# MLP stage: stores of the modulated input moved from the GpSimd queue to the Sync queue, with the Sync engine's load and store order rewritten

A Trainium2 kernel in raw Bass, reviewed for correctness before it was run.

## The reference

~~~python
import numpy as np
import jax
import jax.numpy as jnp
def _softmax(x, axis=-1):
    return jax.nn.softmax(x, axis=axis)
def _gelu(x):
    return jax.nn.gelu(x, approximate=True)
def _silu(x):
    return jax.nn.silu(x)
def _sigmoid(x):
    return jax.nn.sigmoid(x)
def _layernorm(x, axis=-1, eps=1e-05):
    m = jnp.mean(x, axis=axis, keepdims=True)
    v = jnp.var(x, axis=axis, keepdims=True)
    return (x - m) / jnp.sqrt(v + eps)
def _scatter_add(tgt, idx, src, axis=0):
    return tgt.at[idx].add(src)
def _segment_sum(src, seg, n):
    return jax.ops.segment_sum(src, seg, n)
kernel_name = 'mk_pixart_seq_d1_seqx_r2_af0890'
def setup_inputs(seed: int=0):
    np.random.seed(seed)
    _w = jnp.asarray
    def _rec_inputs():
        import jax
        import jax.numpy as jnp
        _rk = jax.random.key(seed)
        x = -0.0002928 + 1 * jax.random.normal(jax.random.fold_in(_rk, 1), (16, 100, 512), jnp.float32)
        _lenS = 100 - jax.random.randint(jax.random.fold_in(_rk, 7), (16,), 0, max(1, 100 // 4) + 1, jnp.int32)
        _lenS2 = 722 - jax.random.randint(jax.random.fold_in(_rk, 8), (16,), 0, max(1, 722 // 4) + 1, jnp.int32)
        cond_1024 = 0.0061147 + 1.02565 * jax.random.normal(jax.random.fold_in(_rk, 11), (16, 512), jnp.float32)
        _ctx_1024P = jax.random.normal(jax.random.fold_in(_rk, 12), (16, 16, 512), jnp.float32)
        _ctx_1024c = jax.random.dirichlet(jax.random.fold_in(_rk, 512), 0.3 * jnp.ones((16,), jnp.float32), (16, 722))
        _ctx_1024t = jnp.einsum('bsk,bkd->bsd', _ctx_1024c, _ctx_1024P)
        _ctx_1024t = _ctx_1024t * jax.lax.rsqrt(jnp.mean(jnp.square(_ctx_1024t)) + 1e-12) * 0.953939
        ctx_1024 = -0.00265004 + 0.998804 * (_ctx_1024t + 0.3 * jax.random.normal(jax.random.fold_in(_rk, 612), (16, 722, 512), jnp.float32))
        return (x, cond_1024, ctx_1024)
    x, cond_1024, ctx_1024 = _rec_inputs()
    def _L0_xcond_setup():
        import jax, jax.numpy as jnp
        import numpy as np
        LN_EPS = 1e-06
        def _ln(x):
            mu = jnp.mean(x, axis=-1, keepdims=True)
            var = jnp.var(x, axis=-1, keepdims=True)
            return (x - mu) * jax.lax.rsqrt(var + LN_EPS)
        key = jax.random.key(seed)
        H, NH = (512, 16)
        B, N, S = (4, 512, 77)
        MLP = int(H * 4.0)
        ks = jax.random.split(key, 20)
        s = 1.0 / np.sqrt(H)
        return {'x': jax.random.normal(ks[0], (B, N, H), jnp.float32), 'c': jax.random.normal(ks[1], (B, H), jnp.float32), 'context': jax.random.normal(ks[2], (B, S, H), jnp.float32), 'W_mod': jax.random.normal(ks[3], (H, 6 * H), jnp.float32) * s, 'b_mod': jnp.zeros((6 * H,), jnp.float32), 'W_qkv': jax.random.normal(ks[4], (H, 3 * H), jnp.float32) * s, 'b_qkv': jnp.zeros((3 * H,), jnp.float32), 'W_proj': jax.random.normal(ks[5], (H, H), jnp.float32) * s, 'b_proj': jnp.zeros((H,), jnp.float32), 'W_qc': jax.random.normal(ks[6], (H, H), jnp.float32) * s, 'b_qc': jnp.zeros((H,), jnp.float32), 'W_kvc': jax.random.normal(ks[7], (H, 2 * H), jnp.float32) * s, 'b_kvc': jnp.zeros((2 * H,), jnp.float32), 'W_cproj': jax.random.normal(ks[8], (H, H), jnp.float32) * s, 'b_cproj': jnp.zeros((H,), jnp.float32), 'W_mlp1': jax.random.normal(ks[9], (H, MLP), jnp.float32) * s, 'b_mlp1': jnp.zeros((MLP,), jnp.float32), 'W_mlp2': jax.random.normal(ks[10], (MLP, H), jnp.float32) * (1.0 / np.sqrt(MLP)), 'b_mlp2': jnp.zeros((H,), jnp.float32)}
    _L0_xcond_all = _L0_xcond_setup()
    _L0_xcond_in = {k: v for k, v in _L0_xcond_all.items() if k in ('W_mod', 'b_mod', 'W_qkv', 'b_qkv', 'W_proj', 'b_proj', 'W_qc', 'b_qc', 'W_kvc', 'b_kvc', 'W_cproj', 'b_cproj', 'W_mlp1', 'b_mlp1', 'W_mlp2', 'b_mlp2')}
    del _L0_xcond_all
    return {'x': x, 'cond_1024': cond_1024, 'ctx_1024': ctx_1024, 'L0_xcond_W_mod': _L0_xcond_in['W_mod'], 'L0_xcond_b_mod': _L0_xcond_in['b_mod'], 'L0_xcond_W_qkv': _L0_xcond_in['W_qkv'], 'L0_xcond_b_qkv': _L0_xcond_in['b_qkv'], 'L0_xcond_W_proj': _L0_xcond_in['W_proj'], 'L0_xcond_b_proj': _L0_xcond_in['b_proj'], 'L0_xcond_W_qc': _L0_xcond_in['W_qc'], 'L0_xcond_b_qc': _L0_xcond_in['b_qc'], 'L0_xcond_W_kvc': _L0_xcond_in['W_kvc'], 'L0_xcond_b_kvc': _L0_xcond_in['b_kvc'], 'L0_xcond_W_cproj': _L0_xcond_in['W_cproj'], 'L0_xcond_b_cproj': _L0_xcond_in['b_cproj'], 'L0_xcond_W_mlp1': _L0_xcond_in['W_mlp1'], 'L0_xcond_b_mlp1': _L0_xcond_in['b_mlp1'], 'L0_xcond_W_mlp2': _L0_xcond_in['W_mlp2'], 'L0_xcond_b_mlp2': _L0_xcond_in['b_mlp2']}
def reference(x, cond_1024, ctx_1024, L0_xcond_W_mod, L0_xcond_b_mod, L0_xcond_W_qkv, L0_xcond_b_qkv, L0_xcond_W_proj, L0_xcond_b_proj, L0_xcond_W_qc, L0_xcond_b_qc, L0_xcond_W_kvc, L0_xcond_b_kvc, L0_xcond_W_cproj, L0_xcond_b_cproj, L0_xcond_W_mlp1, L0_xcond_b_mlp1, L0_xcond_W_mlp2, L0_xcond_b_mlp2):
    import jax
    import jax.numpy as jnp
    def _L0_xcond_ref(x, c, context, W_mod, b_mod, W_qkv, b_qkv, W_proj, b_proj, W_qc, b_qc, W_kvc, b_kvc, W_cproj, b_cproj, W_mlp1, b_mlp1, W_mlp2, b_mlp2):
        import jax, jax.numpy as jnp
        import numpy as np
        LN_EPS = 1e-06
        def _ln(x):
            mu = jnp.mean(x, axis=-1, keepdims=True)
            var = jnp.var(x, axis=-1, keepdims=True)
            return (x - mu) * jax.lax.rsqrt(var + LN_EPS)
        B, N, H = x.shape
        NH = 16
        hd = H // NH
        scale = hd ** (-0.5)
        c_proj = jax.nn.silu(c) @ W_mod + b_mod
        shift_a, scale_a, gate_a, shift_m, scale_m, gate_m = jnp.split(c_proj, 6, axis=-1)
        def modulate(t, shift, sc):
            return t * (1 + sc[:, None]) + shift[:, None]
        x_norm = modulate(_ln(x), shift_a, scale_a)
        qkv = x_norm @ W_qkv + b_qkv
        q, k, v = jnp.split(qkv, 3, axis=-1)
        q = q.reshape(B, N, NH, hd).transpose(0, 2, 1, 3)
        k = k.reshape(B, N, NH, hd).transpose(0, 2, 1, 3)
        v = v.reshape(B, N, NH, hd).transpose(0, 2, 1, 3)
        attn_w = jax.nn.softmax(jnp.einsum('bhqd,bhkd->bhqk', q, k) * scale, axis=-1)
        attn_out = jnp.einsum('bhqk,bhkd->bhqd', attn_w, v)
        attn_out = attn_out.transpose(0, 2, 1, 3).reshape(B, N, H)
        attn_out = attn_out @ W_proj + b_proj
        x = x + gate_a[:, None] * attn_out
        S = context.shape[1]
        q_c = _ln(x) @ W_qc + b_qc
        kv_c = _ln(context) @ W_kvc + b_kvc
        k_c, v_c = jnp.split(kv_c, 2, axis=-1)
        q_c = q_c.reshape(B, N, NH, hd).transpose(0, 2, 1, 3)
        k_c = k_c.reshape(B, S, NH, hd).transpose(0, 2, 1, 3)
        v_c = v_c.reshape(B, S, NH, hd).transpose(0, 2, 1, 3)
        c_attn_w = jax.nn.softmax(jnp.einsum('bhqd,bhsd->bhqs', q_c, k_c) * scale, axis=-1)
        c_attn_out = jnp.einsum('bhqs,bhsd->bhqd', c_attn_w, v_c)
        c_attn_out = c_attn_out.transpose(0, 2, 1, 3).reshape(B, N, H)
        c_attn_out = c_attn_out @ W_cproj + b_cproj
        x = x + c_attn_out
        x_norm2 = modulate(_ln(x), shift_m, scale_m)
        h = jax.nn.gelu(x_norm2 @ W_mlp1 + b_mlp1)
        h = h @ W_mlp2 + b_mlp2
        x = x + gate_m[:, None] * h
        return x
    x = _L0_xcond_ref(x, cond_1024, ctx_1024, L0_xcond_W_mod, L0_xcond_b_mod, L0_xcond_W_qkv, L0_xcond_b_qkv, L0_xcond_W_proj, L0_xcond_b_proj, L0_xcond_W_qc, L0_xcond_b_qc, L0_xcond_W_kvc, L0_xcond_b_kvc, L0_xcond_W_cproj, L0_xcond_b_cproj, L0_xcond_W_mlp1, L0_xcond_b_mlp1, L0_xcond_W_mlp2, L0_xcond_b_mlp2)
    return x
_drawn_inputs = setup_inputs
def setup_inputs(seed=0):
    import zlib
    import numpy as np
    out = dict(_drawn_inputs(seed))
    spreads = {'L0_xcond_b_mod': (0.0, 0.1),
     'L0_xcond_b_qkv': (0.0, 0.1),
     'L0_xcond_b_proj': (0.0, 0.1),
     'L0_xcond_b_qc': (0.0, 0.572),
     'L0_xcond_b_kvc': (0.0, 0.1),
     'L0_xcond_b_cproj': (0.0, 0.1),
     'L0_xcond_b_mlp1': (0.0, 0.1),
     'L0_xcond_b_mlp2': (0.0, 0.1)}
    factors = {}
    for name, (base, spread) in spreads.items():
        noise = np.random.default_rng([zlib.crc32(name.encode()), seed]).standard_normal(out[name].shape)
        drawn = base * np.exp(spread * noise) if base else spread * noise
        out[name] = jnp.asarray(drawn.astype(out[name].dtype))
    for name, factor in factors.items():
        out[name] = (out[name] * factor).astype(out[name].dtype)
    return out
~~~

## The kernel before

This version passed the check below.

Parts that the change does not touch are left out, as marked.

~~~python
from contextlib import ExitStack
import concourse.bass as bass
from concourse import mybir
F32 = mybir.dt.float32
F32R = mybir.dt.float32r
I32 = mybir.dt.int32
ALU = mybir.AluOpType
ACT = mybir.ActivationFunctionType
AX = mybir.AxisListType
P = 128
B, N, D = 16, 100, 512
S = 722
NH, HD = 16, 32
MLP = 4 * D
FC = D // P
MC = MLP // P
GROUP_BATCHES = 4
GROUPS = B // GROUP_BATCHES
GT = GROUP_BATCHES * N
SCALE = float(HD) ** -0.5
LN_EPS = 1e-6
RSQRT_SEED = 0x5F3759DF
NEWTON_ROUNDS = 3
SEED_STEPS = 3
NEWTON_STEPS = 1 + 4 * NEWTON_ROUNDS
RSQRT_STEPS = SEED_STEPS + 3 * NEWTON_ROUNDS
BIAS_OF = {}
# ... lines 28 to 32 left out
BIAS_COLS = _at
# ... lines 34 to 39 left out
def rsqrt(dve, sem, base, mean_var, var_eps, half_bits, guess, work):
    seed_rsqrt(dve, sem, base, mean_var, var_eps, half_bits, guess)
    for r in range(NEWTON_ROUNDS):
# ... lines 43 to 48 left out
        dve.scalar_tensor_tensor(out=guess, in0=work, scalar=1.5, in1=guess, op0=ALU.add, op1=ALU.mult).then_inc(sem, 1)
def newton_rsqrt(pool, consts, sem, base, mean_var, var_eps, guess, work, neg_mean):
    def after(n):
        wait_apart(pool, consts, sem, base + n)
    pool.tensor_scalar(neg_mean, mean_var[:, :, 0], -1.0, None, ALU.mult).then_inc(sem, 1)
    for r in range(NEWTON_ROUNDS):
# ... lines 55 to 61 left out
        pool.tensor_tensor(guess, guess, work, ALU.mult).then_inc(sem, 1)
def wait_apart(eng, consts, sem, value):
    if not isinstance(value, int):
        value = eng.snap(eng.to_reg(value))
    eng.wait_ge(consts, 48)
    eng.wait_ge(sem, value)
def product3(pe, out, lhs_hi, lhs_lo, rhs_hi, rhs_lo, chunks):
# ... lines 69 to 73 left out
class Shared:
    def __init__(self, nc, ctx):
        def sb(name, shape, dt=F32):
            return ctx.enter_context(nc.sbuf_tensor(name, shape, dt))
# ... lines 78 to 85 left out
        self.consts = ctx.enter_context(nc.semaphore("consts"))
        self.kv_landed = [ctx.enter_context(nc.semaphore(f"kv_landed{i}")) for i in range(2)]
# ... lines 88 to 90 left out
def self_attention_stage(nc, sh, dram):
    GJ = GROUP_BATCHES
    UNITS = 2 * FC
    AHEAD = 3
    chunks = [("qkv", 0), ("qkv", 1), ("qkv", 2), ("proj", 0), ("qc", 0)]
    with ExitStack() as ctx:
        def sb(name, shape, dt=F32):
            return ctx.enter_context(nc.sbuf_tensor(name, shape, dt))
        def sem(name):
            return ctx.enter_context(nc.semaphore(name))
        bank = ctx.enter_context(nc.psum_tensor("bank1", [P, 8, 512], F32))
# ... lines 102 to 104 left out
        with ExitStack() as place:
            w_raw = {kind: place.enter_context(nc.sbuf_tensor(f"w{kind}_raw", [P, FC, n], F32)) for kind, n in columns.items()}
# ... lines 107 to 168 left out
        def _(sp):
            sp.dma_start(sh.bias, dram["bias_cols"]).then_inc(sh.consts, 16)
            sp.dma_start(sh.ident, dram["ident"]).then_inc(sh.consts, 16)
            sp.dma_start(sh.cond, dram["cond_t"]).then_inc(sh.consts, 16)
            def load_mod(m):
                if m >= 2:
# ... lines 175 to 190 left out
            with sp.Fori(0, GROUPS) as g:
                wait_apart(sp, sh.consts, x1_stored, 16 * g)
                sp.wait_ge(x1_turned, GJ * g)
                sp.dma_start(xt[:], dram["x_t"][:, :, bass.ds(g * GT, GT)]).then_inc(xt_landed, 16)
                sp.wait_ge(x1_ready, FC * g + FC)
                sp.dma_start(dram["x1"][:, :, bass.ds(g * GT, GT)], xt[:]).then_inc(x1_stored, 16)
                sp.wait_ge(q_split, 2 * FC * g + 2 * FC)
                sp.dma_start(dram["q_hi"].rearrange("(f p) t -> p f t", p=P)[:, :, bass.ds(g * GT, GT)],
                             q_hi.bitcast(F32)).then_inc(q_stored, 16)
                sp.dma_start(dram["q_lo"].rearrange("(f p) t -> p f t", p=P)[:, :, bass.ds(g * GT, GT)],
                             q_lo.bitcast(F32)).then_inc(q_stored, 16)
            sp.wait_ge(x1_stored, 16 * GROUPS)
            sp.wait_ge(q_stored, 32 * GROUPS)
        @block.tensor
        def _(pe):
# ... lines 206 to 214 left out
            def turn_x(g, js, first=False):
                for j in js:
# ... lines 217 to 220 left out
                    if j >= 2:
                        pe.wait_ge(xm_ready, GJ * g + j - 1)
                    for f in range(FC):
                        mm = pe.transpose(bank[:, 6 + j % 2, f * N:(f + 1) * N], x_tok[:, j, f * P:(f + 1) * P],
# ... lines 225 to 234 left out
            def body(g, last=False):
# ... lines 236 to 303 left out
                pe.wait_ge(x_split, 2 * GJ * g + 2 * GJ)
                pe.wait_ge(xm_ready, GJ * g + GJ)
                product_qk(0)
                product_qk(1)
# ... lines 308 to 341 left out
                for j in range(GJ):
# ... lines 343 to 347 left out
                    for f in range(FC):
                        mm = pe.transpose(bank[:, 4 + j % 2, f * N:(f + 1) * N], xn[j % 2][:, f * P:(f + 1) * P],
                                          sh.ident[0:N, 0:N])
                    mm.then_inc(xn_back, 1)
                for f in range(FC):
                    if f == 0:
# ... lines 354 to 359 left out
        def _(act):
            act.wait_ge(sh.consts, 48)
            act.activation(sh.silu, sh.cond, ACT.Silu).then_inc(silu_done, 1)
            def round_weights(ks):
# ... lines 364 to 372 left out
            def modulate(g):
                for j in range(GJ):
# ... lines 375 to 378 left out
                    for f in range(FC):
                        last = act.activation(xm[:, f, j * N:(j + 1) * N], bank[:, 6 + j % 2, f * N:(f + 1) * N],
                                              ACT.Identity, bias=gp[:, f, j:j + 1], scale=gp[:, 4 + f, j:j + 1])
                    last.then_inc(xm_ready, 1)
            def body(g, last=False):
                def copy_qk(n):
# ... lines 385 to 423 left out
                for j in range(GJ):
                    act.wait_ge(xn_back, GJ * g + j + 1)
                    act.activation(a_hi[:, :, j * N:(j + 1) * N],
                                   bank[:, 4 + j % 2, 0:GT].rearrange("p (f t) -> p f t", f=FC), ACT.Copy).then_inc(xn_hi, 1)
# ... lines 428 to 434 left out
        def _(dve):
            dve.wait_ge(sh.consts, 48)
            dve.tensor_scalar(sh.b_qc_scaled, sh.bias[:, BIAS_OF["qc"]], SCALE, None, ALU.mult).then_inc(gate_bias, 1)
            def add_mod_bias(m):
# ... lines 439 to 450 left out
            def rstd_of_x(g):
                wait_apart(dve, sh.consts, st_a, GJ * g + GJ)
                for j in range(GJ):
                    dve.bn_aggr(mean_var_a[:, j, :], stats_a[:, j, :]).then_inc(mv_a, 1)
# ... lines 455 to 461 left out
            def split_x(g):
                for j in range(GJ):
                    sl = slice(j * N, (j + 1) * N)
                    dve.wait_ge(xm_ready, GJ * g + j + 1)
                    if j == 0:
                        dve.wait_ge(qk_mm, 2 * FC * g)
                    dve.tensor_copy(x_hi[:, :, sl], xm[:, :, sl]).then_inc(x_split, 1)
                    dve.wait_ge(x_split, 2 * GJ * g + 2 * j + 1)
                    dve.tensor_tensor(x_lo[:, :, sl], xm[:, :, sl], x_hi[:, :, sl].bitcast(F32),
# ... lines 471 to 488 left out
            def body(g, last=False):
# ... lines 490 to 536 left out
                for f in range(FC):
                    dve.wait_ge(gated_done, FC * g + f + 1)
                    if f == 0:
                        dve.wait_ge(xt_landed, 16 * g + 16)
                    dve.tensor_tensor(xt[:, f, :], xt[:, f, :], gated[f % 2][:], ALU.add).then_inc(x1_ready, 1)
                for j in range(GJ):
                    dve.wait_ge(x1_turned, GJ * g + j + 1)
                    dve.bn_stats(stats_b[:, j, :], bank[0:N, j, :]).then_inc(st_b, 1)
                wait_apart(dve, sh.consts, st_b, GJ * g + GJ)
                for j in range(GJ):
                    dve.bn_aggr(mean_var_b[:, j, :], stats_b[:, j, :]).then_inc(mv_b, 1)
# ... lines 548 to 555 left out
                for j in range(GJ):
                    if j >= 2:
                        dve.wait_ge(xn_back, GJ * g + j - 1)
                    dve.tensor_scalar(xn[j % 2][:], bank[0:N, j, :], mean_var_b[:, j, 0:1], rstd_b[:, j:j + 1],
                                      ALU.subtract, ALU.mult).then_inc(ln_b, 1)
# ... lines 561 to 572 left out
        def _(pool):
            pool.memset(v[:, :, :, HD:HD + 1], 1.0).then_inc(ones_set, 1)
            def load_x(g):
                pool.dma_start(x_tok[:], dram["x_tok"][:, bass.ds(g * GJ, GJ), :]).then_inc(x_landed, 16)
            def copy_modulation(g):
                pool.tensor_copy(gp[:], sh.mod[:, 0:8, bass.ds(g * GJ, GJ)]).then_inc(gp_ready, 1)
            def front(g):
                load_x(g)
# ... lines 581 to 583 left out
            def body(g, last=False):
                wait_apart(pool, sh.consts, gated_done, FC * g)
                pool.tensor_copy(gate[:, 0:4, :], sh.mod[:, 8:12, bass.ds(g * GJ, GJ)]).then_inc(gate_ready, 1)
                pool.tensor_copy(gate[:, 4:8, :], sh.gate_bias[:, 0:4, bass.ds(g * GJ, GJ)]).then_inc(gate_ready, 1)
                if not last:
                    wait_apart(pool, sh.consts, x_turned, GJ * g + GJ)
                    load_x(g + 1)
                    wait_apart(pool, sh.consts, xm_ready, GJ * g + GJ)
                    copy_modulation(g + 1)
            groups(pool, front, body)
def cross_attention_stage(nc, sh, dram):
    TILES = [(t * P, min(P, S - t * P)) for t in range((S + P - 1) // P)]
    CT = len(TILES)
    HALF = S // 2
    LN_SLOT = 7
    WIDE = HALF + 1
    V_UNITS = [(t, c) for t in range(CT) for c in range(FC)]
    V_SLOTS = [4, 5, 6, 7, 12, 13, 14, 15]
    V_SHARE = len(V_UNITS) // len(V_SLOTS)
    SLOTS = {0: ["K2a"], 1: ["K2b"], 2: ["K3a"], 3: ["T0", "K3b"], 8: ["T5", "K0a"], 9: ["K0b"], 10: ["K1a"], 11: ["K1b"]}
# ... lines 604 to 606 left out
    ENDS = {s: [x[:2] if x[0] == "V" else x for x in work if x[0] != "V" or int(x[2]) == FC - 1]
            for s, work in SLOTS.items()}
    ORDER = [x for s in range(NH) for x in ENDS[s]]
    OWN = ["K2a", "K2b", "K3a", "K3b"]
    SPLIT = [x for x in ORDER if x[0] != "V"]
    VS = [x for x in ORDER if x[0] == "V"]
    BIG = [x for x in ORDER if x[0] != "T"]
# ... lines 614 to 626 left out
    with ExitStack() as ctx:
        def sb(name, shape, dt=F32):
            return ctx.enter_context(nc.sbuf_tensor(name, shape, dt))
        def sem(name):
            return ctx.enter_context(nc.semaphore(name))
        bank = ctx.enter_context(nc.psum_tensor("bank2", [P, 8, 512], F32))
        PROBS_T, PIECES, OUT, TURNED = 2, 4, 6, 7
# ... lines 634 to 701 left out
        def _(sp):
# ... lines 703 to 718 left out
            def step(b, last_ln=False, last=False):
# ... lines 720 to 727 left out
                if not first:
                    wait_apart(sp, sh.consts, lo_done, splits_done(b, "K2b"))
                    if not is_int(b, 0):
                        sp.wait_ge(s_mm, NH * b - 4)
# ... lines 732 to 756 left out
            sp.wait_ge(att_ready, B)
            sp.dma_start(dram["att"][:, B - 1, :], att[:]).then_inc(att_stored, 16)
            sp.wait_ge(att_stored, 16 * B)
            sp.wait_ge(mod_landed[1], 32)
# ... lines 761 to 939 left out
        def _(dve):
# ... lines 941 to 949 left out
            def ln_seed(m):
                dve.wait_ge(st_done, CT * (m + 1))
                if not is_int(m, 0):
                    wait_apart(dve, sh.consts, ctx_normed, CT * m)
                for t in range(CT):
                    n = TILES[t][1]
# ... lines 956 to 1045 left out
        def _(pool):
# ... lines 1047 to 1049 left out
            def normalise_ctx(m):
                wait_apart(pool, sh.consts, seed_done, SEED_STEPS * (m + 1))
                newton_rsqrt(pool, sh.consts, newton_done, NEWTON_STEPS * m, mean_var[:], var_eps[:], rstd[:],
                             newton_work[:], neg_mean[:])
                pool.wait_ge(newton_done, NEWTON_STEPS * (m + 1))
                for t, (at, n) in enumerate(TILES):
                    if not is_int(m, 0):
                        wait_apart(pool, sh.consts, piece_mm, pieces_done(m - 2, f"T{t}"))
                    pool.tensor_scalar(c_norm[0:n, t, :], c_raw[0:n, t, :], neg_mean[0:n, t:t + 1], rstd[0:n, t:t + 1],
                                       ALU.add, ALU.mult).then_inc(ctx_normed, 1)
            def move_v(b, half):
                pool.wait_ge(v_copied, CT * (b + 1))
                if not is_int(b, 0):
                    wait_apart(pool, sh.consts, pv_mm, 4 * (b - 1) + 2 * half + 2)
                pool.tensor_copy(v_now[:, :, 256 * half:256 * half + 256], v_next[:, :, 256 * half:256 * half + 256]
                                 ).then_inc(v_moved[half], 1)
# ... lines 1066 to 1074 left out
def mlp_stage(nc, sh, dram):
    GJ = GROUP_BATCHES
    PAIRS = GROUPS // 2
    HB = 2
    AHEAD = 4
    quarters = [("w_mlp1", q) for q in range(4)] + [("w_mlp2", q) for q in (3, 2, 1, 0)]
    with ExitStack() as ctx:
        def sb(name, shape, dt=F32):
            return ctx.enter_context(nc.sbuf_tensor(name, shape, dt))
        def sem(name):
            return ctx.enter_context(nc.semaphore(name))
        bank = ctx.enter_context(nc.psum_tensor("bank3", [P, 8, 512], F32))
        wc_hi, wc_lo = sb("wc_hi", [P, FC, D], F32R), sb("wc_lo", [P, FC, D], F32R)
        w1_hi = sb("w1_hi", [P, FC, MLP], F32R)
        with ExitStack() as place:
            w1_raw = place.enter_context(nc.sbuf_tensor("w1_raw", [P, FC, MLP], F32))
        w1_lo = sb("w1_lo", [P, FC, MLP], F32R)
        a_tok = [sb("a_tok", [N, GJ, D])[:]]
        a_hi, a_lo = [sb("a_hi3", [P, FC, GT], F32R)[:]], [sb("a_lo3", [P, FC, GT], F32R)[:]]
        xt, xm = [sb("xt3", [P, FC, GT])[:]], [sb("xm3", [P, FC, GT])[:]]
        with ExitStack() as place:
            def early(name, shape, dt=F32):
                return place.enter_context(nc.sbuf_tensor(name, shape, dt))[:]
            xm.append(early("xm3_1", [P, FC, GT]))
            a_tok.append(early("a_tok_1", [N, GJ, D]))
            xt.append(early("xt3_1", [P, FC, GT]))
            early("gap", [P, MC * D - GJ * D - 2 * FC * GT])
            a_hi.append(early("a_hi3_1", [P, FC, GT], F32R))
            a_lo.append(early("a_lo3_1", [P, FC, GT], F32R))
        w2_hi = sb("w2_hi", [P, MC, D], F32R)
        with ExitStack() as place:
            w2_raw = place.enter_context(nc.sbuf_tensor("w2_raw", [P, MC, D], F32))
        w2_lo = sb("w2_lo", [P, MC, D], F32R)
        m_raw = [sh.raw[:, i, :, 0:GT] for i in range(2)]
        m_hi, m_lo = [wc_hi[:, :, 0:GT], a_hi[0]], [wc_lo[:, :, 0:GT], a_lo[0]]
        hidden_raw, gated = xm[0][:, 0:HB, :], xm[0][:, HB:FC, :]
        h_hi = [sb(f"h_hi{i}", [P, GT], F32R) for i in range(HB)]
        h_lo = [sb(f"h_lo{i}", [P, GT], F32R) for i in range(HB)]
# ... lines 1113 to 1115 left out
        var_eps, half_bits = sb("var_eps3", [N, 2, GJ]), sb("half_bits3", [N, 2, GJ], I32)
        rstd, newton_work = sb("rstd3", [N, 2, GJ]), sb("newton_work3", [N, GJ])
        w1_landed = [sem(f"w1_landed{i}") for i in range(2)]
        w2_landed = [sem(f"w2_landed{i}") for i in range(4)]
        w_hi_done, w_lo_done, c_hi_done, c_split, gp_ready = (
            sem(n) for n in ("w_hi_done3", "w_lo_done3", "c_hi_done3", "c_split", "gp_ready3"))
        a_landed, x1_landed = ([sem(f"{n}{i}") for i in range(2)] for n in ("a_landed", "x1_landed"))
        x2_stored, xm_stored = ([sem(f"{n}{i}") for i in range(2)] for n in ("x2_stored", "xm_stored"))
        a_added = sem("a_added")
        a_turned, a_split, c_mm, x2_ready, x2_turned = (sem(n) for n in ("a_turned", "a_split", "c_mm", "x2_ready", "x2_turned"))
        st_done, mv_done, rstd_done, normed = (sem(n) for n in ("st_done3", "mv_done3", "rstd_done3", "normed3"))
        xn_back, xm_ready, m_split = sem("xn_back3"), sem("xm_ready3"), sem("m_split")
        m_landed, x2_landed, out_stored = [sem(f"m_landed{i}") for i in range(2)], sem("x2_landed"), sem("out_stored")
        h_mm, gelu_done, h_split, y_mm, gated_done, y_ready = (
            sem(n) for n in ("h_mm", "gelu_done", "h_split", "y_mm", "gated_done3", "y_ready"))
        gp2_ready = sem("gp2_ready")
        def quarter(k):
            name, q = quarters[k]
            if name == "w_mlp1":
                return (w[:, :, q * 512:(q + 1) * 512] for w in (w1_raw, w1_hi, w1_lo))
            return (w[:, 4 * q:4 * q + 4, :] for w in (w2_raw, w2_hi, w2_lo))
        block = ctx.enter_context(nc.Block())
        @block.sync
        def _(sp):
            def load_quarter(k):
                name, q = quarters[k]
                raw, _, _ = quarter(k)
                if name == "w_mlp1":
                    if k >= 2:
                        sp.wait_ge(w_hi_done, k - 1)
                    sp.dma_start(raw, dram[name][:, :, q * 512:(q + 1) * 512]
                                 ).then_inc(w1_landed[k % 2], 16)
                else:
                    sp.dma_start(raw, dram[name][:, 4 * q:4 * q + 4, :]).then_inc(w2_landed[k - 4], 16)
            def load_mlp_input(g):
                if g >= 2:
                    sp.wait_ge(m_split, 2 * FC * (g - 1))
                else:
                    sp.wait_ge(xm_stored[g], 16)
                    sp.wait_ge(c_split, 1)
                if g == 3:
                    sp.wait_ge(xm_stored[1], 32)
                elif g == 2:
                    sp.wait_ge(xm_stored[0], 32)
                sp.dma_start(m_raw[g % 2], dram["xm"][:, :, g * GT:(g + 1) * GT]).then_inc(m_landed[g % 2], 16)
            for g in range(GROUPS):
                i = g % 2
                if g >= 2:
                    sp.wait_ge(xn_back, GJ * (g - 1))
                sp.dma_start(a_tok[i], dram["att"][:, g * GJ:(g + 1) * GJ, :]).then_inc(a_landed[i], 16)
                if i == 1:
                    for s in (g - 1, g):
                        if g >= 2:
                            sp.wait_ge(x2_stored[s % 2], 16)
                        sp.dma_start(xt[s % 2], dram["x1"][:, :, s * GT:(s + 1) * GT]).then_inc(x1_landed[s % 2], 16)
                    if g == 1:
                        for k in range(4):
                            load_quarter(k)
            load_quarter(4)
            load_quarter(5)
            sp.wait_ge(c_mm, FC * GROUPS)
            load_mlp_input(0)
            load_mlp_input(1)
            load_quarter(6)
            load_quarter(7)
            for i in range(2):
                sp.wait_ge(x2_stored[i], 16 * PAIRS)
            sp.wait_ge(x2_turned, GJ * GROUPS)
            for g in range(GROUPS):
                if 2 <= g + 1 < GROUPS:
                    load_mlp_input(g + 1)
                if g >= 1:
                    sp.wait_ge(out_stored, 16 * g)
                sp.dma_start(xt[0], dram["x2"][:, :, g * GT:(g + 1) * GT]).then_inc(x2_landed, 16)
                sp.wait_ge(y_ready, FC * g + FC)
                sp.dma_start(dram["out"][:, :, g * GT:(g + 1) * GT], xt[0]).then_inc(out_stored, 16)
            sp.wait_ge(out_stored, 16 * GROUPS)
        @block.tensor
        def _(pe):
            pe.wait_ge(c_split, 1)
            with pe.Fori(0, PAIRS) as p:
                for i in range(2):
                    g = 2 * p + i
                    for j in range(GJ):
                        if j == 0:
                            pe.wait_ge(a_landed[i], 16 * p + 16)
                            pe.wait_ge(normed, 2 * GJ * p)
                            pe.wait_ge(xm_ready, 2 * GJ * p)
                        if j >= 2:
                            pe.wait_ge(a_added, GJ * g + j - 1)
                        for f in range(FC):
                            mm = pe.transpose(bank[:, 4 * i + j % 2, f * N:(f + 1) * N], a_tok[i][:, j, f * P:(f + 1) * P],
                                              sh.ident[0:N, 0:N])
                        mm.then_inc(a_turned, 1)
                for i in range(2):
                    g = 2 * p + i
                    for f in range(FC):
                        if f == 0:
                            pe.wait_ge(a_split, 2 * GJ * g + 2 * GJ)
                            pe.wait_ge(a_added, GJ * g + GJ)
                        product3(pe, bank[:, 4 * i + f, 0:GT],
                                 lambda c: wc_hi[:, c, f * P:(f + 1) * P], lambda c: wc_lo[:, c, f * P:(f + 1) * P],
                                 lambda c: a_hi[i][:, c, :], lambda c: a_lo[i][:, c, :], FC).then_inc(c_mm, 1)
                for i in range(2):
                    g = 2 * p + i
                    for j in range(GJ):
                        if j == 0:
                            pe.wait_ge(x2_ready, FC * g + FC)
                        for f in range(FC):
                            mm = pe.transpose(bank[0:N, 4 * i + j, f * P:(f + 1) * P], xt[i][:, f, j * N:(j + 1) * N], sh.ident)
                        mm.then_inc(x2_turned, 1)
                for i in range(2):
                    g = 2 * p + i
                    for j in range(GJ):
                        pe.wait_ge(normed, GJ * g + max(j + 1, 4))
                        if j >= 2:
                            pe.wait_ge(xm_ready, GJ * g + j - 1)
                        for f in range(FC):
                            mm = pe.transpose(bank[:, 4 * i + 2 + j % 2, f * N:(f + 1) * N], a_tok[i][:, j, f * P:(f + 1) * P],
                                              sh.ident[0:N, 0:N])
                        mm.then_inc(xn_back, 1)
            pe.wait_ge(w_lo_done, 4)
            pe.wait_ge(normed, GJ * GROUPS)
            pe.wait_ge(xm_ready, GJ * GROUPS)
            with pe.Fori(0, PAIRS) as p:
                for i in range(2):
                    g = 2 * p + i
# ... lines 1243 to 1270 left out
        def _(act):
            act.activation(wc_hi[:], sh.raw[:, 1], ACT.Copy).then_inc(c_hi_done, 1)
            with act.Fori(0, PAIRS) as p:
                for i in range(2):
                    g = 2 * p + i
                    for j in range(GJ):
                        act.wait_ge(a_turned, GJ * g + j + 1)
                        if j == 0:
                            act.wait_ge(xm_stored[i], 16 * p)
                        for f in range(FC):
                            last = act.activation(xm[i][:, f, j * N:(j + 1) * N], bank[:, 4 * i + j % 2, f * N:(f + 1) * N],
# ... lines 1282 to 1287 left out
                for i in range(2):
                    g = 2 * p + i
                    for j in range(GJ):
                        act.wait_ge(xn_back, GJ * g + j + 1)
                        if j == 0:
                            act.wait_ge(gp_ready, 2 * p + 2)
                            act.wait_ge(a_split, 2 * GJ * (g + 1))
                        for f in range(FC):
                            last = act.activation(xm[i][:, f, j * N:(j + 1) * N], bank[:, 4 * i + 2 + j % 2, f * N:(f + 1) * N],
                                                  ACT.Identity, bias=gp[:, i, f, j:j + 1], scale=gp[:, i, 4 + f, j:j + 1])
                        last.then_inc(xm_ready, 1)
            for k in range(4, 8):
                act.wait_ge(w2_landed[k - 4], 16)
                if k == 5:
                    act.wait_ge(x2_stored[1], 16 * PAIRS)
                if k == 7:
                    act.wait_ge(xm_stored[1], 16 * PAIRS)
                raw, hi, _ = quarter(k)
                act.activation(hi, raw, ACT.Copy).then_inc(w_hi_done, 1)
            act.wait_ge(xm_stored[0], 16 * PAIRS)
            with act.Fori(0, PAIRS) as p:
                for i in range(2):
# ... lines 1310 to 1327 left out
        def _(dve):
            dve.wait_ge(c_hi_done, 1)
            dve.tensor_tensor(wc_lo[:], sh.raw[:, 1], wc_hi[:].bitcast(F32), ALU.subtract).then_inc(c_split, 1)
            with dve.Fori(0, PAIRS) as p:
                for i in range(2):
                    g = 2 * p + i
                    for j in range(GJ):
                        sl = slice(j * N, (j + 1) * N)
                        dve.wait_ge(a_added, GJ * g + j + 1)
                        if j == 0:
                            dve.wait_ge(c_mm, 2 * FC * p)
                        dve.tensor_copy(a_hi[i][:, :, sl], xm[i][:, :, sl]).then_inc(a_split, 1)
                        dve.wait_ge(a_split, 2 * GJ * g + 2 * j + 1)
                        dve.tensor_tensor(a_lo[i][:, :, sl], xm[i][:, :, sl], a_hi[i][:, :, sl].bitcast(F32),
                                          ALU.subtract).then_inc(a_split, 1)
                for i in range(2):
                    g = 2 * p + i
                    for f in range(FC):
                        dve.wait_ge(c_mm, FC * g + f + 1)
                        if f == 0:
                            dve.wait_ge(x1_landed[i], 16 * p + 16)
                        dve.scalar_tensor_tensor(out=xt[i][:, f, :], in0=bank[:, 4 * i + f, 0:GT], scalar=sh.b("cproj", f),
                                                 in1=xt[i][:, f, :], op0=ALU.add, op1=ALU.add).then_inc(x2_ready, 1)
                for i in range(2):
                    g = 2 * p + i
                    for j in range(GJ):
                        dve.wait_ge(x2_turned, GJ * g + j + 1)
                        dve.bn_stats(stats[:, i, j, :], bank[0:N, 4 * i + j, :]).then_inc(st_done, 1)
                    wait_apart(dve, sh.consts, st_done, GJ * g + GJ)
                    for j in range(GJ):
                        dve.bn_aggr(mean_var[:, i, j, :], stats[:, i, j, :]).then_inc(mv_done, 1)
# ... lines 1359 to 1362 left out
                    for j in range(GJ):
                        dve.wait_ge(a_turned, GJ * g + GJ)
                        dve.tensor_scalar(a_tok[i][:, j, :], bank[0:N, 4 * i + j, :], mean_var[:, i, j, 0:1], rstd[:, i, j:j + 1],
                                          ALU.subtract, ALU.mult).then_inc(normed, 1)
                for q in range(2):
                    qs = bass.ds((2 * p + q) * 512, 512)
                    dve.wait_ge(w_hi_done, 2 * p + q + 1)
                    dve.tensor_tensor(w1_lo[:, :, qs], w1_raw[:, :, qs], w1_hi[:, :, qs].bitcast(F32),
                                      ALU.subtract).then_inc(w_lo_done, 1)
            def split_input(g, i, loads):
                for f in range(FC):
                    if f == 0:
                        dve.wait_ge(m_landed[i], 16 * loads)
                        if not (isinstance(g, int) and g == 0):
                            dve.wait_ge(h_mm, MC * (g - 1))
                    dve.tensor_copy(m_hi[i][:, f, :], m_raw[i][:, f, :]).then_inc(m_split, 1)
                    dve.wait_ge(m_split, 2 * FC * g + 2 * f + 1)
                    dve.tensor_tensor(m_lo[i][:, f, :], m_raw[i][:, f, :], m_hi[i][:, f, :].bitcast(F32),
                                      ALU.subtract).then_inc(m_split, 1)
            dve.wait_ge(c_mm, FC * GROUPS)
            split_input(0, 0, 1)
            for k in range(4, 8):
                raw, hi, lo = quarter(k)
                dve.wait_ge(w_hi_done, k + 1)
                dve.tensor_tensor(lo, raw, hi.bitcast(F32), ALU.subtract).then_inc(w_lo_done, 1)
            def mlp_pair(p, last=False):
                for i in range(2):
                    g = 2 * p + i
                    for c in range(MC):
                        dve.wait_ge(gelu_done, MC * g + c + 1)
                        if c >= HB:
                            dve.wait_ge(y_mm, MC * g + c - HB + 1)
                        elif c == 0:
                            dve.wait_ge(y_mm, MC * g)
                        dve.tensor_copy(h_hi[c % HB][:], hidden_raw[:, c % HB, :]).then_inc(h_split, 1)
                        dve.wait_ge(h_split, 2 * MC * g + 2 * c + 1)
                        dve.tensor_tensor(h_lo[c % HB][:], hidden_raw[:, c % HB, :], h_hi[c % HB][:].bitcast(F32),
                                          ALU.subtract).then_inc(h_split, 1)
                        if c == MC // 2 and not (last and i == 1):
                            split_input(g + 1, (i + 1) % 2, p + 1 + i)
                    for f in range(FC):
                        if f == 0:
                            dve.wait_ge(x2_landed, 16 * g + 16)
                        dve.wait_ge(gated_done, FC * g + f + 1)
                        dve.tensor_tensor(xt[0][:, f, :], xt[0][:, f, :], gated[:, f % 2, :], ALU.add).then_inc(y_ready, 1)
            with dve.Fori(0, PAIRS - 1) as p:
                mlp_pair(p)
            mlp_pair(PAIRS - 1, last=True)
        @block.gpsimd
        def _(pool):
            with pool.Fori(0, PAIRS) as p:
                wait_apart(pool, sh.consts, xm_ready, 2 * GJ * p)
                for i in range(2):
                    pool.tensor_copy(gp[:, i], sh.mod[:, 12:20, bass.ds((2 * p + i) * GJ, GJ)]).then_inc(gp_ready, 1)
                for i in range(2):
                    g = 2 * p + i
                    wait_apart(pool, sh.consts, x2_ready, FC * g + FC)
                    pool.dma_start(dram["x2"][:, :, bass.ds(g * GT, GT)], xt[i]).then_inc(x2_stored[i], 16)
                for i in range(2):
                    g = 2 * p + i
                    wait_apart(pool, sh.consts, xm_ready, GJ * g + GJ)
                    pool.dma_start(dram["xm"][:, :, bass.ds(g * GT, GT)], xm[i]).then_inc(xm_stored[i], 16)
            with pool.Fori(0, GROUPS) as g:
                wait_apart(pool, sh.consts, gated_done, FC * g)
                pool.tensor_copy(gp2[:, 0:4, :], sh.mod[:, 20:24, bass.ds(g * GJ, GJ)]).then_inc(gp2_ready, 1)
                pool.tensor_copy(gp2[:, 4:8, :], sh.gate_bias[:, 4:8, bass.ds(g * GJ, GJ)]).then_inc(gp2_ready, 1)
def build(nc, x_tok, x_t, ctx_tok, cond_t, bias_cols, ident, w_mod, w_qkv, w_proj, w_qc, w_kvc, w_cproj, w_mlp1, w_mlp2, out):
    dram = {"x_tok": x_tok, "x_t": x_t, "ctx": ctx_tok, "cond_t": cond_t, "bias_cols": bias_cols, "ident": ident,
            "w_mod": w_mod, "w_qkv": w_qkv, "w_proj": w_proj, "w_qc": w_qc, "w_kvc": w_kvc, "w_cproj": w_cproj,
            "w_mlp1": w_mlp1, "w_mlp2": w_mlp2, "out": out}
    dram["x1"] = nc.dram_tensor("scratch_x1", (P, FC, B * N), F32, kind="Internal").ap()
    dram["q_hi"] = nc.dram_tensor("scratch_q_hi", (D, B * N), F32, kind="Internal").ap()
    dram["q_lo"] = nc.dram_tensor("scratch_q_lo", (D, B * N), F32, kind="Internal").ap()
    dram["att"] = nc.dram_tensor("scratch_att", (N, B, D), F32, kind="Internal").ap()
    for name in ("x2", "xm"):
        dram[name] = nc.dram_tensor("scratch_" + name, (P, FC, B * N), F32, kind="Internal").ap()
    with ExitStack() as ctx:
        sh = Shared(nc, ctx)
        self_attention_stage(nc, sh, dram)
        cross_attention_stage(nc, sh, dram)
        mlp_stage(nc, sh, dram)
_INS = ["x_tok", "x_t", "ctx_tok", "cond_t", "bias_cols", "ident", "w_mod", "w_qkv", "w_proj", "w_qc", "w_kvc",
        "w_cproj", "w_mlp1", "w_mlp2"]
def kernel(x, cond_1024, ctx_1024, L0_xcond_W_mod, L0_xcond_b_mod, L0_xcond_W_qkv, L0_xcond_b_qkv,
           L0_xcond_W_proj, L0_xcond_b_proj, L0_xcond_W_qc, L0_xcond_b_qc, L0_xcond_W_kvc, L0_xcond_b_kvc,
           L0_xcond_W_cproj, L0_xcond_b_cproj, L0_xcond_W_mlp1, L0_xcond_b_mlp1, L0_xcond_W_mlp2,
           L0_xcond_b_mlp2):
    import numpy as _np
    import concourse.bacc as _bacc
    from concourse import mybir as _mybir
    from concourse.bass_utils import run_bass_kernel_spmd as _run
    def chunked(w):
        return _np.ascontiguousarray(_np.asarray(w).reshape(-1, 128, w.shape[1]).transpose(1, 0, 2))
    x = _np.asarray(x)
    biases = [L0_xcond_b_mod, L0_xcond_b_qkv, L0_xcond_b_proj, L0_xcond_b_qc, L0_xcond_b_kvc,
              L0_xcond_b_cproj, L0_xcond_b_mlp1, L0_xcond_b_mlp2]
    laid = {
        "x_tok": _np.ascontiguousarray(x.transpose(1, 0, 2)),
        "x_t": chunked(x.reshape(-1, x.shape[2]).T),
        "ctx_tok": _np.ascontiguousarray(ctx_1024),
        "cond_t": chunked(_np.asarray(cond_1024).T),
        "bias_cols": _np.ascontiguousarray(_np.concatenate([_np.asarray(b) for b in biases]).reshape(-1, 128).T),
        "ident": _np.eye(128, dtype=_np.float32),
        "w_mod": chunked(L0_xcond_W_mod), "w_qkv": chunked(L0_xcond_W_qkv), "w_proj": chunked(L0_xcond_W_proj),
        "w_qc": chunked(L0_xcond_W_qc), "w_kvc": chunked(L0_xcond_W_kvc), "w_cproj": chunked(L0_xcond_W_cproj),
        "w_mlp1": chunked(L0_xcond_W_mlp1), "w_mlp2": chunked(L0_xcond_W_mlp2),
    }
    nc = _bacc.Bacc("TRN2", target_bir_lowering=False, num_devices=1)
    arrays, args = {}, []
    for name in _INS:
        a = laid[name]
        arrays[f"in_{name}_dram"] = a
        args.append(nc.dram_tensor(f"in_{name}_dram", a.shape, _mybir.dt.from_np(a.dtype), kind="ExternalInput").ap())
    args.append(nc.dram_tensor("out_0_dram", (P, FC, B * N), _mybir.dt.float32, kind="ExternalOutput").ap())
# ... lines 1477 to 1481 left out
~~~

## The change

The rewrite takes the `xm` scratch stores off the GpSimd program and issues them from Sync through a `store_mlp_input` helper. GpSimd keeps only the `x2` stores and the modulation copies. Sync now reloads each group's residual in that group's own turn, instead of in pairs. The last two `w_mlp2` quarters are fetched before the MLP inputs, so weight rounding can start earlier.

~~~diff
--- before.py
+++ after.py
@@ -1157,30 +1157,36 @@
                     sp.wait_ge(xm_stored[1], 32)
                 elif g == 2:
                     sp.wait_ge(xm_stored[0], 32)
                 sp.dma_start(m_raw[g % 2], dram["xm"][:, :, g * GT:(g + 1) * GT]).then_inc(m_landed[g % 2], 16)
-            for g in range(GROUPS):
-                i = g % 2
-                if g >= 2:
-                    sp.wait_ge(xn_back, GJ * (g - 1))
-                sp.dma_start(a_tok[i], dram["att"][:, g * GJ:(g + 1) * GJ, :]).then_inc(a_landed[i], 16)
-                if i == 1:
-                    for s in (g - 1, g):
-                        if g >= 2:
-                            sp.wait_ge(x2_stored[s % 2], 16)
-                        sp.dma_start(xt[s % 2], dram["x1"][:, :, s * GT:(s + 1) * GT]).then_inc(x1_landed[s % 2], 16)
-                    if g == 1:
-                        for k in range(4):
-                            load_quarter(k)
+            def load_attention(g):
+                sp.dma_start(a_tok[g % 2], dram["att"][:, g * GJ:(g + 1) * GJ, :]).then_inc(a_landed[g % 2], 16)
+            def load_residual(g):
+                sp.dma_start(xt[g % 2], dram["x1"][:, :, g * GT:(g + 1) * GT]).then_inc(x1_landed[g % 2], 16)
+            def store_mlp_input(g):
+                sp.wait_ge(xm_ready, GJ * g + GJ)
+                sp.dma_start(dram["xm"][:, :, g * GT:(g + 1) * GT], xm[g % 2]).then_inc(xm_stored[g % 2], 16)
+            load_attention(0)
+            load_attention(1)
+            load_residual(0)
+            load_residual(1)
+            for k in range(4):
+                load_quarter(k)
+            for g in range(2, GROUPS):
+                sp.wait_ge(xn_back, GJ * (g - 1))
+                load_attention(g)
+                store_mlp_input(g - 2)
+                sp.wait_ge(x2_stored[g % 2], 16 * (g // 2))
+                load_residual(g)
             load_quarter(4)
             load_quarter(5)
             sp.wait_ge(c_mm, FC * GROUPS)
+            load_quarter(6)
+            load_quarter(7)
             load_mlp_input(0)
             load_mlp_input(1)
-            load_quarter(6)
-            load_quarter(7)
-            for i in range(2):
-                sp.wait_ge(x2_stored[i], 16 * PAIRS)
+            for g in range(GROUPS - 2, GROUPS):
+                store_mlp_input(g)
             sp.wait_ge(x2_turned, GJ * GROUPS)
             for g in range(GROUPS):
                 if 2 <= g + 1 < GROUPS:
                     load_mlp_input(g + 1)
@@ -1417,12 +1423,8 @@
                 for i in range(2):
                     g = 2 * p + i
                     wait_apart(pool, sh.consts, x2_ready, FC * g + FC)
                     pool.dma_start(dram["x2"][:, :, bass.ds(g * GT, GT)], xt[i]).then_inc(x2_stored[i], 16)
-                for i in range(2):
-                    g = 2 * p + i
-                    wait_apart(pool, sh.consts, xm_ready, GJ * g + GJ)
-                    pool.dma_start(dram["xm"][:, :, bass.ds(g * GT, GT)], xm[i]).then_inc(xm_stored[i], 16)
             with pool.Fori(0, GROUPS) as g:
                 wait_apart(pool, sh.consts, gated_done, FC * g)
                 pool.tensor_copy(gp2[:, 0:4, :], sh.mod[:, 20:24, bass.ds(g * GJ, GJ)]).then_inc(gp2_ready, 1)
                 pool.tensor_copy(gp2[:, 4:8, :], sh.gate_bias[:, 4:8, bass.ds(g * GJ, GJ)]).then_inc(gp2_ready, 1)
~~~

## The check

The check is the build for the chip, then a run in the instruction-level simulator with its race detector on. The run must end, and the outputs must be finite and agree with the reference within bounds. The ways it can end:

A. it passes
B. a data race: two accesses to the same memory (SBUF, PSUM or DRAM) that nothing orders, a PSUM bank conflict among them
C. a semaphore race: a wait that different increments can meet, or an increment or clear that is not ordered with a wait and can change what the wait sees
D. deadlock or hang: instructions wait on each other for ever, whether the build finds the cycle, the simulator stops, or the run times out
E. NaN or inf turns up in an output or on the way
F. wrong values: finite, but they differ from the reference by more than the check allows
G. a read of memory that was never written or still holds another tile's data, or an access out of bounds
H. the build refuses the kernel: no space, an operand or instruction that the hardware rules do not allow, or a check of the builder such as low-precision accumulation
I. the chip stops the program with an error

## The review, before the run

**Sync loop, g = 2 and 3.**
- `load_attention(g)` follows `sp.wait_ge(xn_back, GJ * (g - 1))`, that is 4 and 8. The last transposes out of that `a_tok` slot are done. Safe.
- `load_residual(g)` overwrites `xt[g % 2]` after `x2_stored[g % 2] >= 16`, so the first store from that slot has landed. The PE reads of the slot are covered too: `xn_back` follows `normed`, and `normed` follows `x2_turned`. Safe.
- `store_mlp_input(0)` and `(1)` wait for `xm_ready` 4 and 8, both reached in pair 0. ACT in pair 1 waits for `xm_stored[i] >= 16` before it rewrites `xm[i]`. Safe, and no cycle.

**Weight quarters.** The early tiles and the gap take 1600 + 2048 + 1600 + 2944 = 8192 floats, exactly `w2_hi`. So `a_hi[1]` and `a_lo[1]` lie at floats 0..3200 of `w2_raw`.
- Quarters 4 and 5 write 4096..8192 and touch neither.
- Quarters 6 and 7 write 0..4096, after `c_mm >= 16`, when the last product has read both. Moving them ahead of the input loads is safe.
- ACT rounding at k = 5 waits for `x2_stored[1] >= 32`, and at k = 7 for `xm_stored[1] >= 32`. Both still arrive.

**Deadlock.** `c_mm >= 16` needs `att` groups 2 and 3 and the first two `xm` stores, all issued earlier. `store_mlp_input(2)` and `(3)` need `xm_ready` 12 and 16 from ACT's first loop, which does not need quarters 4 to 7. No cycle.

**Semaphores.** `xm_stored[i]` steps 16 then 32. The second store of a slot is issued only after ACT saw the first. `m_landed` and `x1_landed` are likewise one transfer at a time.

**GpSimd.** Pair 1 rewrites `gp` after `xm_ready >= 8`. The `gp2` copies may now start earlier. `gp2` appears to be its own tile, though its allocation is not shown.

**Least trusted: `xt[0]` at the start of the final Sync loop.** The old code ran `for i in range(2): sp.wait_ge(x2_stored[i], 16 * PAIRS)` before `sp.dma_start(xt[0], dram["x2"][...])`. That wait is gone. What remains is `sp.wait_ge(x2_turned, GJ * GROUPS)` plus `xm_ready >= 16` inside the helper.

GpSimd in pair 1 issues `pool.dma_start(dram["x2"][...], xt[i]).then_inc(x2_stored[i], 16)`. For group 2 this reads `xt[0]` and raises `x2_stored[0]` from 16 to 32.

Sync's largest wait on `x2_stored[0]` is now `16 * (g // 2)` = 16, at g = 2. That covers group 0's store only.

An indirect path does not appear:
- `x2_turned` is counted by PE, which reads `xt[0]` independently of the store.
- `xm_ready` comes from ACT through `xn_back`, `gp_ready` and `a_split`. `gp_ready` for pair 1 is raised before the `x2` stores are issued.
- ACT's k = 5 wait is on `x2_stored[1]`, and comes after its last `xm_ready`.

So the load of `x2` group 0 into `xt[0]` is unordered against the group 2 store still reading `xt[0]`: a write after read in SBUF.

The load at g = 2 also reads `dram["x2"]` group 2, and no wait before it asks for `x2_stored[0]` >= 32, the count of the store that wrote it. Group 3's load is behind ACT's wait on `x2_stored[1]`, which reaches Sync through `y_ready`.

The Trainium skill's page "DMA: Bandwidth & Descriptors" says only a full completion semaphore orders two DMAs; here even the queues differ. In time the store probably ends well before the load, so the values would likely be right. The race detector looks for ordering, and there is none.

**Numerics and shapes.** Slices, dtypes and arithmetic are unchanged.

Chances: A 13%, B 79%, C 3%, D 2%, E 0.5%, F 1%, G 1%, H 0.5%, I 0%.

Forecast: B

## The result

The version failed with a data race.

~~~text
RaceCondition: Single-core race (core 0)
WRITE(xt3) without proper synchronization with prior op READ(xt3) that updates x2_stored0 to 32, but this WRITE only waited on x2_stored0 >= 16. Both are SDMA packets (numbered per (queue, engine) ring, over the whole run, in the order their producers registered them): prior is packets on SWDGE queue 0 (qPoolDynamic) engines 0,1,2,3,4,5,6,7,8,9,10,11,12,13,14,15 (#6 on engine 0); current is packets on HWDGE queue of SP (qSPDynamicHW) engines 0,1,2,3,4,5,6,7,8,9,10,11,12,13,14,15 (#1031 on engine 0): different DMA queues, and nothing but a waited semaphore orders packets across queues. Remedy:  [cut]
Prior Instruction I-9400 :  PL DMACopy out=[dt.float32@scratch_x2_set:R[Pool_tmp_9398][[1600, 512], [1, 1], [1, 400]], R64[Pool_bcreg1_lo:Pool_bcreg1_hi]] in=[dt.float32@xt3_set:[[1600, 128], [400, 4], [1, 400]], R64[Pool_bcreg1_lo:Pool_bcreg1_hi]] queue=qPoolDynamic mode=Copy oob_is_err=True cce_op=AluOpType.bypass single_packet=False ant_dge_precooked=False  update:S[x2_stored0]+=16
Current Instruction I-6927 :  SP DMACopy wait:S[x2_turned]>=16 out=[dt.float32@xt3_set:[[1600, 128], [400, 4], [1, 400]]] in=[dt.float32@scratch_x2_set:[[1600, 512], [1, 1], [1, 400]]] queue=qSPDynamicHW mode=Copy oob_is_err=True cce_op=AluOpType.bypass single_packet=False ant_dge_precooked=False  update:S[x2_landed]+=16
~~~

## The repair

A later version passed the same check. Against the failing version:

~~~diff
--- before.py
+++ after.py
@@ -1180,18 +1180,20 @@
             load_quarter(4)
             load_quarter(5)
             sp.wait_ge(c_mm, FC * GROUPS)
             load_quarter(6)
             load_quarter(7)
             load_mlp_input(0)
             load_mlp_input(1)
             for g in range(GROUPS - 2, GROUPS):
                 store_mlp_input(g)
+            for i in range(2):
+                sp.wait_ge(x2_stored[i], 16 * PAIRS)
             sp.wait_ge(x2_turned, GJ * GROUPS)
             for g in range(GROUPS):
                 if 2 <= g + 1 < GROUPS:
                     load_mlp_input(g + 1)
                 if g >= 1:
                     sp.wait_ge(out_stored, 16 * g)
                 sp.dma_start(xt[0], dram["x2"][:, :, g * GT:(g + 1) * GT]).then_inc(x2_landed, 16)
                 sp.wait_ge(y_ready, FC * g + FC)
                 sp.dma_start(dram["out"][:, :, g * GT:(g + 1) * GT], xt[0]).then_inc(out_stored, 16)
~~~

## Why

**The fault.** The change deleted these lines, which stood in Sync's program before its last loop:

`for i in range(2): sp.wait_ge(x2_stored[i], 16 * PAIRS)`

A loop that calls `store_mlp_input(g)` took their place. That helper waits on `xm_ready` and raises `xm_stored`, so it says nothing about the `x2` stores.

**The two accesses.** GpSimd issues `pool.dma_start(dram["x2"][:, :, bass.ds(g * GT, GT)], xt[i]).then_inc(x2_stored[i], 16)`. With `PAIRS` = 2, `x2_stored[0]` goes to 16 for group 0 and to 32 for group 2. The prior read in the message "updates x2_stored0 to 32", so it is the store of group 2 (p = 1, i = 0), reading `xt[0]`.

The current write carries `wait:S[x2_turned]>=16`. That is `sp.wait_ge(x2_turned, GJ * GROUPS)`, 4 × 4 = 16. At g = 0 of the last loop, `2 <= g + 1` and `g >= 1` are both false. The next DMA is therefore `sp.dma_start(xt[0], dram["x2"][...])` for group 0, and its output is `xt3`, as the message shows.

**The arithmetic.** Sync still waits on `x2_stored[0]` once, in `sp.wait_ge(x2_stored[g % 2], 16 * (g // 2))` at g = 2, for 16. That covers group 0's store. The message says the same: "only waited on x2_stored0 >= 16", against 32.

**No other path.**
- `x2_turned` is raised by PE, which reads `xt[i]` independently of the store.
- `xm_ready` reaches 16 in ACT's first loop, before any printed ACT wait on an `x2_stored`.
- ACT's wait at k = 5 is on `x2_stored[1]`, and its effect first reaches Sync through `y_ready`, after the g = 0 load.

The store runs on `qPoolDynamic` and the load on `qSPDynamicHW`, so a shared queue does not order them either.

**The repair.** It puts the two waits back, after the last `store_mlp_input` calls and before the `x2_turned` wait. The one for i = 0 asks `x2_stored[0] >= 32`, so group 2's store must have completed before `xt[0]` is overwritten. That is a real ordering, so it cures the race and does not merely quiet the check.

The same wait also stands before the load at g = 2, which reads the DRAM range that the group 2 store wrote. The tool message names only the `xt3` pair, so whether that second pair would have been reported is not shown.

The wait for i = 1 is not needed for the reported pair: the last loop never writes `xt[1]`. Its DRAM partner, the load at g = 3, is already behind ACT's k = 5 wait through `w_hi_done`, DVE and `y_ready`. A repair with the i = 0 wait alone was not run.

**Unrelated lines.** The repair leaves the rest of the change alone: the `xm` stores on Sync, the per-group residual loads and the earlier `load_quarter(6)` and `load_quarter(7)`. The repaired version passes with all of them.

**Not settled.** The evidence does not show whether the values were wrong in the failing run, or how long the store was still in flight when the load was issued.

## On a chip

It is a real hazard on a chip, dependent on timing: if the load overtook the store, `dram["x2"]` for group 2 would receive group 0's values and the outputs of that group would be wrong without an error. This rests on the code and on the Trainium skill's page "DMA: Bandwidth & Descriptors", which says that DMAs are ordered only by waiting for the first one's completion semaphore. Whether it would ever happen at the real timing was not run.

## The review in hindsight

The review was right about the letter, the buffer and the pair of instructions.

The deciding step was to list Sync's remaining waits on one semaphore and compare numbers: "Sync's largest wait on `x2_stored[0]` is now `16 * (g // 2)` = 16, at g = 2", against a store that raises it to 32. The tool message gives exactly these two values.

It then closed the indirect routes one by one: `x2_turned`, `xm_ready`, and ACT's k = 5 wait on the other slot's semaphore. On the printed code, that left the deleted wait as the only ordering and not a redundant one.

The remark that the store "probably ends well before the load" is a guess about timing that no run shown confirms, but the forecast did not depend on it.

## What to carry to other kernels

When a change deletes a wait, list every later access that the wait protected, then find the largest value of that semaphore still waited for on the same path and compare it with the count of the last transfer. A DMA store out of a buffer is a reader in its own right: a semaphore from a compute engine that reads the same buffer, and is not ordered after the store by its own waits or through another engine's, says nothing about whether the store has finished. With one semaphore per slot, a wait on the other slot's semaphore does not stand in for it when its effect reaches the overwriting engine only after the overwrite is issued, as with ACT's k = 5 wait here.
